# A change to a kernel

A Trainium2 kernel in raw Bass. Each change is traced through the code before it is run; then its result is given, and at the end why.

## The inputs

The reference program's inputs, by name, type and shape:

~~~text
dense_ctx: float32 [1024, 16]
ids: int32 [1024, 32]
tbl_0: float32 [125000, 64]
tbl_1: float32 [1000, 64]
tbl_2: float32 [125000, 64]
tbl_3: float32 [12500, 64]
tbl_4: float32 [125000, 64]
tbl_5: float32 [12500, 64]
tbl_6: float32 [1250, 64]
tbl_7: float32 [1000, 64]
tbl_8: float32 [12500, 64]
tbl_9: float32 [1000, 64]
tbl_10: float32 [12500, 64]
tbl_11: float32 [1000, 64]
tbl_12: float32 [12500, 64]
tbl_13: float32 [1250, 64]
tbl_14: float32 [1250, 64]
tbl_15: float32 [12500, 64]
tbl_16: float32 [12500, 64]
tbl_17: float32 [1000, 64]
tbl_18: float32 [12500, 64]
tbl_19: float32 [1250, 64]
tbl_20: float32 [1250, 64]
tbl_21: float32 [1000, 64]
tbl_22: float32 [1250, 64]
tbl_23: float32 [1250, 64]
tbl_24: float32 [1250, 64]
tbl_25: float32 [1250, 64]
tbl_26: float32 [1000, 64]
tbl_27: float32 [1000, 64]
tbl_28: float32 [1000, 64]
tbl_29: float32 [1000, 64]
tbl_30: float32 [1000, 64]
tbl_31: float32 [1000, 64]
W_top1: float32 [512, 512]
b_top1: float32 [512]
W_top2: float32 [512, 256]
b_top2: float32 [256]
W_top3: float32 [256, 1]
L0_rec_W: float32 [496, 64, 64]
~~~

## The kernel

This version passes the check below.

~~~python
import concourse.bass as bass
from concourse import mybir
from contextlib import ExitStack
FP32 = mybir.dt.float32
INT32 = mybir.dt.int32
ALU = mybir.AluOpType
ACT = mybir.ActivationFunctionType
FP32R = mybir.dt.float32r
BATCH, FIELDS, DIM, DENSE = 1024, 32, 64, 16
PAIRS = FIELDS * (FIELDS - 1) // 2
HID1, HID2 = 512, 256
PART = 128
HALF = 512
HALVES = BATCH // HALF
TILES = BATCH // PART
LEVELS = FIELDS // 2
KT = 4
O1, O2 = HID1 // PART, HID2 // PART
TURNS = [[(i, m) for m in range((i + 1) // 2, LEVELS)] for i in reversed(range(FIELDS))]
FIRST = [sum(len(t) for t in TURNS[:n]) for n in range(FIELDS + 1)]
BLOCKS = [b for t in TURNS for b in t]
NB = len(BLOCKS)
GROUP = 4
GROUPS = NB // GROUP
GROUPS_PER_KT = GROUPS // KT
CHUNK = 4
LAG = 2
AHEAD = 4
LRING, PRING, ROWRING, XRING, RAWRING = 3, 5, 5, 3, 3
def pair_row(i, j):
    return i * (2 * FIELDS - i - 1) // 2 + j - i - 1
def chunks(n):
    return (len(TURNS[n]) + CHUNK - 1) // CHUNK
CHUNKS_BEFORE = [sum(chunks(k) for k in range(n)) for n in range(FIELDS + 1)]
def prepares_after(n, k):
    return n + 1 < FIELDS and k == max(0, len(TURNS[n]) - AHEAD)
def ring_uses():
    u, of_field, of_block = 2, [0, 1], []
    for n, turn in enumerate(TURNS):
        for k in range(len(turn)):
            of_block.append(u)
            u += 1
            if prepares_after(n, k) and n + 1 > 1:
                of_field.append(u)
                u += 1
    return of_field, of_block, u
FIELD_USE, BLOCK_USE, TOP_USE = ring_uses()
USER = {**{u: ("field", n) for n, u in enumerate(FIELD_USE)}, **{u: ("block", b) for b, u in enumerate(BLOCK_USE)}}
def group_after(b):
    done = b - LAG
    return done // GROUP if done >= 0 and done % GROUP == GROUP - 1 else None
def groups_left():
    return [g for g in range(GROUPS) if GROUP * g + GROUP - 1 + LAG >= NB]
def place(b):
    g = b // GROUP
    return g // GROUPS_PER_KT, 32 * (b % GROUP) + 2 * (g % GROUPS_PER_KT)
def top1_runs(n):
    runs = {}
    for b in range(FIRST[n], FIRST[n + 1]):
        i, m = BLOCKS[b]
        part, at = place(b)
        for two in range(2):
            if 2 * m + two > i:
                runs.setdefault((part, b % GROUP, two), []).append((at + two, pair_row(i, 2 * m + two)))
    return [(part, *rows[0], len(rows)) for (part, _, _), rows in runs.items()]
def build(nc, dense_ctx, ids, tables, W_top1, b_top1, W_top2, b_top2, W_top3, W, y):
    ctx = ExitStack()
    with ctx:
        def sb(name, shape, dt=FP32):
            return ctx.enter_context(nc.sbuf_tensor(name, shape, dt))
        def sem(name):
            return ctx.enter_context(nc.semaphore(name))
        ids_sb = sb("ids_sb", [PART, TILES, FIELDS], INT32)
        dense_sb = sb("dense_sb", [PART, TILES, DENSE])
        rows = sb("rows", [PART, ROWRING, TILES, 2, DIM])
        xT = sb("xT", [PART, LEVELS, BATCH])
        xsplit = sb("xsplit", [PART, XRING, 2, BATCH], FP32R)
        wraw = sb("wraw", [PART, RAWRING, LEVELS * PART])
        wsplit = sb("wsplit", [PART, 2, LEVELS * PART], FP32R)
        prod = sb("prod", [PART, PRING, BATCH])
        w1 = sb("w1", [PART, KT, HID1])
        w1d = sb("w1d", [DENSE, HID1])
        w2 = sb("w2", [PART, O1, HID2])
        w3 = sb("w3", [PART, O2])
        b1 = sb("b1", [PART, O1])
        b2 = sb("b2", [PART, O2])
        zT = sb("zT", [PART, KT, BATCH])
        denseT = sb("denseT", [DENSE, BATCH])
        ident = sb("ident", [PART, PART])
        pick = sb("pick", [PART, 62])
        h1T, h2T = xT[:, 0:O1, :], xT[:, O1:O1 + O2, :]
        ysb = xT[0:1, O1 + O2, :]
        ring = ctx.enter_context(nc.psum_tensor("ring", [PART, LRING, HALVES, HALF], FP32))
        zacc = ctx.enter_context(nc.psum_tensor("zacc", [PART, HALVES, HALF], FP32))
        ids_in = sem("ids_in")
        dense_in = sem("dense_in")
        consts_in = sem("consts_in")
        w1_in = sem("w1_in")
        w1_zeroed = sem("w1_zeroed")
        pads_zeroed = sem("pads_zeroed")
        w_in = [sem(f"w_in{r}") for r in range(RAWRING)]
        w_high = sem("w_high")
        w_low = sem("w_low")
        rows_in = [sem(f"rows_in{r}") for r in range(ROWRING)]
        ident_zeroed = sem("ident_zeroed")
        ident_made = sem("ident_made")
        pick_zeroed = sem("pick_zeroed")
        pick_made = sem("pick_made")
        rows_twice = sem("rows_twice")
        x_transposed = sem("x_transposed")
        x_high = sem("x_high")
        x_low = sem("x_low")
        x_ready = sem("x_ready")
        dense_transposed = sem("dense_transposed")
        dense_ready = sem("dense_ready")
        left_ready = sem("left_ready")
        prod_ready = sem("prod_ready")
        groups_summed = sem("groups_summed")
        z_ready = sem("z_ready")
        h1_summed = sem("h1_summed")
        h1_ready = sem("h1_ready")
        h2_summed = sem("h2_summed")
        h2_ready = sem("h2_ready")
        y_summed = sem("y_summed")
        y_ready = sem("y_ready")
        y_out = sem("y_out")
        W1_DMAS = sum(len(top1_runs(n)) for n in range(FIELDS))
        block = ctx.enter_context(nc.Block())
        @block.sync
        def _(sp):
            sp.dma_start(ids_sb[:, :, :], ids.rearrange("(t p) f -> p t f", p=PART)).then_inc(ids_in, 16)
            for n in range(1, FIELDS):
                i = FIELDS - 1 - n
                at = DIM * (1 - i % 2)
                if n - RAWRING >= 1:
                    sp.wait_ge(w_low, CHUNKS_BEFORE[n - RAWRING + 1])
                for two in range(2):
                    sp.dma_start(
                        wraw[DIM * two:DIM * two + DIM, n % RAWRING, at:at + n * DIM].rearrange("d (p e) -> d p e", e=DIM),
                        W[pair_row(i, i + 1):pair_row(i, i + 1) + n, :, :].rearrange("p d e -> d p e"),
                    ).then_inc(w_in[n % RAWRING], 16)
                if n == 1:
                    sp.dma_start(dense_sb[:, :, :], dense_ctx.rearrange("(t p) k -> p t k", p=PART)).then_inc(dense_in, 16)
                    sp.wait_ge(w1_zeroed, 1)
                for part, partition, row, count in top1_runs(n):
                    sp.dma_start(w1[partition:partition + 2 * (count - 1) + 1:2, part, :],
                                 W_top1[row:row + 2 * GROUP * (count - 1) + 1:2 * GROUP, :]).then_inc(w1_in, 16)
            sp.dma_start(w1d[:, :], W_top1[PAIRS:PAIRS + DENSE, :]).then_inc(consts_in, 16)
            sp.dma_start(w2[:, :, :], W_top2.rearrange("(k p) n -> p k n", p=PART)).then_inc(consts_in, 16)
            sp.dma_start(w3[:, :], W_top3.rearrange("(k p) n -> p (k n)", p=PART),
                         allow_slow_non_contiguous=True).then_inc(consts_in, 16)
            sp.dma_start(b1[:, :], b_top1.rearrange("(k p) -> p k", p=PART),
                         allow_slow_non_contiguous=True).then_inc(consts_in, 16)
            sp.dma_start(b2[:, :], b_top2.rearrange("(k p) -> p k", p=PART),
                         allow_slow_non_contiguous=True).then_inc(consts_in, 16)
            sp.wait_ge(y_ready, 1)
            sp.dma_start(y.rearrange("b n -> n b"), ysb).then_inc(y_out, 16)
            sp.wait_ge(y_out, 16)
        @block.gpsimd
        def _(pool):
            nc.gpsimd.memset(ident[:, :], 0.0).then_inc(ident_zeroed, 1)
            pool.wait_ge(ident_zeroed, 1)
            nc.gpsimd.affine_select(out=ident[:, :], in_=ident[:, :], compare_op=ALU.not_equal, fill=1.0,
                                    base=0, pattern=[[-1, PART]], channel_multiplier=1).then_inc(ident_made, 1)
            pool.wait_ge(ids_in, 16)
            for n in range(FIELDS):
                f = FIELDS - 1 - n
                if n >= ROWRING:
                    pool.wait_ge(x_transposed, n - ROWRING + 1)
                for t in range(TILES):
                    nc.gpsimd.indirect_dma_start(
                        rows[:, n % ROWRING, t, 0, :], None, tables[f][:, :],
                        bass.IndirectOffsetOnAxis(ap=ids_sb[:, t, f:f + 1], axis=0),
                    ).then_inc(rows_in[n % ROWRING], 16)
        @block.tensor
        def _(pe):
            def wait_ring(u):
                if u < LRING:
                    return
                kind, k = USER[u - LRING]
                if kind == "block":
                    pe.wait_ge(prod_ready, k + 1)
                else:
                    pe.wait_ge(x_low, k + 1)
                    pe.wait_ge(x_ready, k + 1)
            def transpose_field(n):
                u = FIELD_USE[n]
                pe.wait_ge(rows_twice, n + 1)
                wait_ring(u)
                for t in range(TILES):
                    at = PART * (t % (TILES // HALVES))
                    last = nc.tensor.transpose(ring[:, u % LRING, t // (TILES // HALVES), at:at + PART],
                                               rows[:, n % ROWRING, t, :, :].rearrange("p a d -> p (a d)"), ident[:, :])
                last.then_inc(x_transposed, 1)
            def sum_group(g):
                part, k = g // GROUPS_PER_KT, g % GROUPS_PER_KT
                pe.wait_ge(prod_ready, GROUP * g + GROUP)
                if k == 0 and part > 0:
                    pe.wait_ge(z_ready, part)
                for h in range(HALVES):
                    for q in range(GROUP):
                        last = nc.tensor.matmul(zacc[32 * q:32 * q + 32, h, :], pick[:, 30 - 2 * k:62 - 2 * k],
                                                prod[:, (GROUP * g + q) % PRING, HALF * h:HALF * h + HALF],
                                                start=(k == 0), stop=(k == GROUPS_PER_KT - 1), skip_group_check=True)
                last.then_inc(groups_summed, 1)
            pe.wait_ge(ident_made, 1)
            pe.wait_ge(dense_in, 16)
            for t in range(TILES):
                at = PART * (t % (TILES // HALVES))
                last = nc.tensor.transpose(zacc[0:DENSE, t // (TILES // HALVES), at:at + PART], dense_sb[:, t, :], ident[:, :])
            last.then_inc(dense_transposed, 1)
            transpose_field(0)
            transpose_field(1)
            pe.wait_ge(dense_ready, 1)
            pe.wait_ge(pads_zeroed, 1)
            pe.wait_ge(pick_made, 2)
            for n, turn in enumerate(TURNS):
                if turn:
                    pe.wait_ge(x_low, n + 1)
                for k in range(len(turn)):
                    b = FIRST[n] + k
                    u = BLOCK_USE[b]
                    if k % CHUNK == 0:
                        pe.wait_ge(w_low, CHUNKS_BEFORE[n] + k // CHUNK + 1)
                    wait_ring(u)
                    for part in range(2):
                        for h in range(HALVES):
                            last = nc.tensor.matmul(ring[:, u % LRING, h, :], wsplit[:, n % 2, PART * k:PART * k + PART],
                                                    xsplit[:, n % XRING, 1 - part, HALF * h:HALF * h + HALF],
                                                    start=(part == 0), stop=(part == 1))
                    last.then_inc(left_ready, 1)
                    if prepares_after(n, k) and n + 1 > 1:
                        transpose_field(n + 1)
                    g = group_after(b)
                    if g is not None:
                        sum_group(g)
            for g in groups_left():
                sum_group(g)
            pe.wait_ge(prod_ready, NB)
            pe.wait_ge(w1_in, 16 * W1_DMAS)
            pe.wait_ge(consts_in, 16 * 5)
            for o in range(O1):
                cols = slice(PART * o, PART * o + PART)
                if o >= LRING:
                    pe.wait_ge(h1_ready, o - LRING + 1)
                for h in range(HALVES):
                    at = slice(HALF * h, HALF * h + HALF)
                    nc.tensor.matmul(ring[:, o % LRING, h, :], w1d[:, cols], denseT[:, at], start=True, stop=False)
                    for k in range(KT):
                        if o == 0 and h == 0:
                            pe.wait_ge(z_ready, k + 1)
                        last = nc.tensor.matmul(ring[:, o % LRING, h, :], w1[:, k, cols], zT[:, k, at],
                                                start=False, stop=(k == KT - 1))
                last.then_inc(h1_summed, 1)
            for o in range(O2):
                for h in range(HALVES):
                    for k in range(O1):
                        if o == 0 and h == 0:
                            pe.wait_ge(h1_ready, max(k, 1) + 1)
                        last = nc.tensor.matmul(ring[:, (O1 + o) % LRING, h, :], w2[:, k, PART * o:PART * o + PART],
                                                h1T[:, k, HALF * h:HALF * h + HALF], start=(k == 0), stop=(k == O1 - 1))
                last.then_inc(h2_summed, 1)
            for k in range(O2):
                pe.wait_ge(h2_ready, k + 1)
                for h in range(HALVES):
                    last = nc.tensor.matmul(ring[0:1, (O1 + O2) % LRING, h, :], w3[:, k:k + 1],
                                            h2T[:, k, HALF * h:HALF * h + HALF], start=(k == 0), stop=(k == O2 - 1))
            last.then_inc(y_summed, 1)
        @block.vector
        def _(dve):
            nc.vector.memset(pick[:, :], 0.0).then_inc(pick_zeroed, 1)
            nc.vector.memset(wsplit[:, 1, 0:DIM].bitcast(FP32), 0.0).then_inc(pads_zeroed, 1)
            nc.vector.memset(w1[:, :, :], 0.0).then_inc(w1_zeroed, 1)
            dve.wait_ge(pick_zeroed, 1)
            nc.vector.memset(pick[0:DIM, 30:31], 1.0).then_inc(pick_made, 1)
            nc.vector.memset(pick[DIM:PART, 31:32], 1.0).then_inc(pick_made, 1)
            def weights_low(n, c):
                dve.wait_ge(w_high, n)
                i = FIELDS - 1 - n
                first = DIM * (1 - i % 2) if c == 0 else PART * CHUNK * c
                cols = slice(first, PART * min(len(TURNS[n]), CHUNK * (c + 1)))
                nc.vector.tensor_tensor(wsplit[DIM:PART, n % 2, cols], wraw[DIM:PART, n % RAWRING, cols],
                                        wsplit[DIM:PART, n % 2, cols].bitcast(FP32), ALU.subtract).then_inc(w_low, 1)
            def field_low(n):
                dve.wait_ge(x_high, n + 1)
                dve.wait_ge(x_ready, n + 1)
                u = FIELD_USE[n]
                nc.vector.tensor_tensor(xsplit[:, n % XRING, 1, :], ring[:, u % LRING, :, :].rearrange("p h c -> p (h c)"),
                                        xsplit[:, n % XRING, 0, :].bitcast(FP32), ALU.subtract).then_inc(x_low, 1)
            weights_low(1, 0)
            field_low(0)
            field_low(1)
            for n, turn in enumerate(TURNS):
                for k, (i, m) in enumerate(turn):
                    b = FIRST[n] + k
                    u = BLOCK_USE[b]
                    dve.wait_ge(left_ready, b + 1)
                    if k == 0:
                        dve.wait_ge(x_ready, n + 1)
                    if b >= PRING:
                        dve.wait_ge(groups_summed, (b - PRING) // GROUP + 1)
                    nc.vector.tensor_tensor(prod[:, b % PRING, :], ring[:, u % LRING, :, :].rearrange("p h c -> p (h c)"),
                                            xT[:, m, :], ALU.mult).then_inc(prod_ready, 1)
                    if n + 1 < FIELDS:
                        for c in range(chunks(n + 1)):
                            if k == min(CHUNK * c, len(turn) - 1):
                                weights_low(n + 1, c)
                    if n + 1 < FIELDS and n + 1 > 1 and k == min(max(0, len(turn) - AHEAD) + 1, len(turn) - 1):
                        field_low(n + 1)
        @block.scalar
        def _(act):
            def copy_rows(n):
                act.wait_ge(rows_in[n % ROWRING], 16 * TILES * (n // ROWRING + 1))
                nc.scalar.copy(rows[:, n % ROWRING, :, 1, :], rows[:, n % ROWRING, :, 0, :]).then_inc(rows_twice, 1)
            def copy_field(n):
                u = FIELD_USE[n]
                act.wait_ge(x_transposed, n + 1)
                if n >= XRING:
                    act.wait_ge(left_ready, FIRST[n - XRING + 1])
                flat = ring[:, u % LRING, :, :].rearrange("p h c -> p (h c)")
                nc.scalar.copy(xsplit[:, n % XRING, 0, :], flat).then_inc(x_high, 1)
                f = FIELDS - 1 - n
                half = slice(DIM * (f % 2), DIM * (f % 2) + DIM)
                nc.scalar.copy(xT[half, f // 2, :], flat[half, :]).then_inc(x_ready, 1)
            def weights_high(n):
                i = FIELDS - 1 - n
                act.wait_ge(w_in[n % RAWRING], 32 * ((n - 1) // RAWRING + 1 if n % RAWRING else n // RAWRING))
                if n > 2:
                    act.wait_ge(left_ready, FIRST[n - 1])
                cols = slice(DIM * (1 - i % 2), PART * len(TURNS[n]))
                nc.scalar.copy(wsplit[:, n % 2, cols], wraw[:, n % RAWRING, cols]).then_inc(w_high, 1)
            def copy_part(g):
                part = g // GROUPS_PER_KT
                act.wait_ge(groups_summed, g + 1)
                nc.scalar.copy(zT[:, part, :], zacc[:, :, :].rearrange("p h c -> p (h c)")).then_inc(z_ready, 1)
            weights_high(1)
            act.wait_ge(dense_transposed, 1)
            nc.scalar.copy(denseT[:, :], zacc[0:DENSE, :, :].rearrange("p h c -> p (h c)")).then_inc(dense_ready, 1)
            copy_rows(0)
            copy_field(0)
            copy_rows(1)
            copy_field(1)
            for n, turn in enumerate(TURNS):
                if turn and n + 1 < FIELDS:
                    weights_high(n + 1)
                    copy_rows(n + 1)
                for k in range(len(turn)):
                    if prepares_after(n, k) and n + 1 > 1:
                        copy_field(n + 1)
                    g = group_after(FIRST[n] + k)
                    if g is not None and g % GROUPS_PER_KT == GROUPS_PER_KT - 1:
                        copy_part(g)
            copy_part(GROUPS - 1)
            act.wait_ge(consts_in, 16 * 5)
            for o in range(O1):
                act.wait_ge(h1_summed, o + 1)
                nc.scalar.activation(h1T[:, o, :], ring[:, o % LRING, :, :].rearrange("p h c -> p (h c)"), ACT.Relu,
                                     bias=b1[:, o:o + 1]).then_inc(h1_ready, 1)
            for o in range(O2):
                act.wait_ge(h2_summed, o + 1)
                nc.scalar.activation(h2T[:, o, :], ring[:, (O1 + o) % LRING, :, :].rearrange("p h c -> p (h c)"), ACT.Relu,
                                     bias=b2[:, o:o + 1]).then_inc(h2_ready, 1)
            act.wait_ge(y_summed, 1)
            nc.scalar.copy(ysb, ring[0:1, (O1 + O2) % LRING, :, :].rearrange("p h c -> p (h c)")).then_inc(y_ready, 1)
TABLES = [f"tbl_{f}" for f in range(FIELDS)]
INPUTS = ["dense_ctx", "ids", *TABLES, "W_top1", "b_top1", "W_top2", "b_top2", "W_top3", "L0_rec_W"]
def kernel(**inputs):
    import numpy as np
    import concourse.bacc as bacc
    from concourse.bass_utils import run_bass_kernel_spmd
    nc = bacc.Bacc("TRN2", target_bir_lowering=False, num_devices=1)
    arrays, aps = {}, {}
    for name in INPUTS:
        a = np.ascontiguousarray(inputs[name])
        arrays[f"in_{name}"] = a
        aps[name] = nc.dram_tensor(f"in_{name}", a.shape, mybir.dt.from_np(a.dtype), kind="ExternalInput").ap()
    y = nc.dram_tensor("out_y", (BATCH, 1), FP32, kind="ExternalOutput").ap()
    build(nc, aps["dense_ctx"], aps["ids"], [aps[t] for t in TABLES], aps["W_top1"], aps["b_top1"],
          aps["W_top2"], aps["b_top2"], aps["W_top3"], aps["L0_rec_W"], y)
    r = run_bass_kernel_spmd(nc, [arrays], core_ids=[0])
    return r.results[0]["out_y"]
~~~

## The check

Each version is built for the chip and then run in the instruction-level simulator with its race detector on. The run must end, and the outputs must be finite and agree with the reference within bounds. A version can fail by a data race, a semaphore race, a deadlock, NaN or inf, wrong values, a read of memory that it has not written, or a refusal by the build. The simulator fills memory that was never written with NaN and refuses most reads of bytes that still belong to an earlier tile. The race detector takes semaphore waits and drains, with what follows from them, as order. Queue order serves between TensorE's matmuls and transposes, except in the row-tile case below; on another engine it does not order a compute instruction's write after an earlier compute instruction's read, whatever the distance. It also counts as data races, when nothing orders them, two engines on one PSUM bank and 32-partition quadrant, reads included; two matmuls from different row tiles of one tiling mode into one bank and quadrant; and two Pool instructions in which different Q7 cores both read or both write the same 16 partitions, the cores being counted from each operand's start partition. A wait on an engine's compute instruction covers its earlier compute instructions. Most reads of SBUF or PSUM bytes last written under another tensor's name are refused, padding included.

## Change 1, to the kernel above

~~~diff
--- before.py
+++ after.py
@@ -24,31 +24,37 @@
 GROUPS = NB // GROUP
 GROUPS_PER_KT = GROUPS // KT
 CHUNK = 4
-LAG = 2
+LAG = 3
+POOL_FROM = 18
 AHEAD = 4
-LRING, PRING, ROWRING, XRING, RAWRING = 3, 5, 5, 3, 3
+LRING, PRING, ROWRING, XRING, RAWRING = 3, 8, 4, 3, 2
 def pair_row(i, j):
     return i * (2 * FIELDS - i - 1) // 2 + j - i - 1
 def chunks(n):
     return (len(TURNS[n]) + CHUNK - 1) // CHUNK
+def weights_chunk(n, c, size=CHUNK):
+    first = DIM * (n % 2) if c == 0 else PART * size * c
+    return slice(first, PART * min(len(TURNS[n]), size * (c + 1)))
 CHUNKS_BEFORE = [sum(chunks(k) for k in range(n)) for n in range(FIELDS + 1)]
-def prepares_after(n, k):
-    return n + 1 < FIELDS and k == max(0, len(TURNS[n]) - AHEAD)
+def group_after(b):
+    done = b - LAG
+    return done // GROUP if done >= 0 and done % GROUP == GROUP - 1 else None
+def prepared_after(n):
+    late = max(0, len(TURNS[n]) - AHEAD)
+    return max([k for k in range(late + 1) if group_after(FIRST[n] + k) is not None][-1:] or [late])
+PREPARED_AFTER = [None] + [prepared_after(n) for n in range(1, FIELDS - 1)] + [None]
 def ring_uses():
     u, of_field, of_block = 2, [0, 1], []
     for n, turn in enumerate(TURNS):
         for k in range(len(turn)):
             of_block.append(u)
             u += 1
-            if prepares_after(n, k) and n + 1 > 1:
+            if k == PREPARED_AFTER[n]:
                 of_field.append(u)
                 u += 1
     return of_field, of_block, u
 FIELD_USE, BLOCK_USE, TOP_USE = ring_uses()
 USER = {**{u: ("field", n) for n, u in enumerate(FIELD_USE)}, **{u: ("block", b) for b, u in enumerate(BLOCK_USE)}}
-def group_after(b):
-    done = b - LAG
-    return done // GROUP if done >= 0 and done % GROUP == GROUP - 1 else None
 def groups_left():
     return [g for g in range(GROUPS) if GROUP * g + GROUP - 1 + LAG >= NB]
 def place(b):
@@ -101,6 +107,7 @@
         w_in = [sem(f"w_in{r}") for r in range(RAWRING)]
         w_high = sem("w_high")
         w_low = sem("w_low")
+        w_low_pool = sem("w_low_pool")
         rows_in = [sem(f"rows_in{r}") for r in range(ROWRING)]
         ident_zeroed = sem("ident_zeroed")
         ident_made = sem("ident_made")
@@ -132,8 +139,11 @@
             for n in range(1, FIELDS):
                 i = FIELDS - 1 - n
                 at = DIM * (1 - i % 2)
-                if n - RAWRING >= 1:
-                    sp.wait_ge(w_low, CHUNKS_BEFORE[n - RAWRING + 1])
+                old = n - RAWRING
+                if old >= POOL_FROM:
+                    sp.wait_ge(w_low_pool, old - POOL_FROM + 1)
+                elif old >= 1:
+                    sp.wait_ge(w_low, CHUNKS_BEFORE[old + 1])
                 for two in range(2):
                     sp.dma_start(
                         wraw[DIM * two:DIM * two + DIM, n % RAWRING, at:at + n * DIM].rearrange("d (p e) -> d p e", e=DIM),
@@ -163,8 +173,15 @@
             nc.gpsimd.affine_select(out=ident[:, :], in_=ident[:, :], compare_op=ALU.not_equal, fill=1.0,
                                     base=0, pattern=[[-1, PART]], channel_multiplier=1).then_inc(ident_made, 1)
             pool.wait_ge(ids_in, 16)
+            def weights_low(n):
+                pool.wait_ge(w_high, n)
+                cols = weights_chunk(n, 0, LEVELS)
+                nc.gpsimd.tensor_tensor(wsplit[DIM:PART, n % 2, cols], wraw[DIM:PART, n % RAWRING, cols],
+                                        wsplit[DIM:PART, n % 2, cols].bitcast(FP32), ALU.subtract).then_inc(w_low_pool, 1)
             for n in range(FIELDS):
                 f = FIELDS - 1 - n
+                if n - ROWRING >= POOL_FROM:
+                    weights_low(n - ROWRING)
                 if n >= ROWRING:
                     pool.wait_ge(x_transposed, n - ROWRING + 1)
                 for t in range(TILES):
@@ -172,6 +189,8 @@
                         rows[:, n % ROWRING, t, 0, :], None, tables[f][:, :],
                         bass.IndirectOffsetOnAxis(ap=ids_sb[:, t, f:f + 1], axis=0),
                     ).then_inc(rows_in[n % ROWRING], 16)
+            for n in range(FIELDS - ROWRING, FIELDS):
+                weights_low(n)
         @block.tensor
         def _(pe):
             def wait_ring(u):
@@ -220,7 +239,9 @@
                 for k in range(len(turn)):
                     b = FIRST[n] + k
                     u = BLOCK_USE[b]
-                    if k % CHUNK == 0:
+                    if n >= POOL_FROM and k == 0:
+                        pe.wait_ge(w_low_pool, n - POOL_FROM + 1)
+                    if n < POOL_FROM and k % CHUNK == 0:
                         pe.wait_ge(w_low, CHUNKS_BEFORE[n] + k // CHUNK + 1)
                     wait_ring(u)
                     for part in range(2):
@@ -229,7 +250,7 @@
                                                     xsplit[:, n % XRING, 1 - part, HALF * h:HALF * h + HALF],
                                                     start=(part == 0), stop=(part == 1))
                     last.then_inc(left_ready, 1)
-                    if prepares_after(n, k) and n + 1 > 1:
+                    if k == PREPARED_AFTER[n]:
                         transpose_field(n + 1)
                     g = group_after(b)
                     if g is not None:
@@ -276,9 +297,7 @@
             nc.vector.memset(pick[DIM:PART, 31:32], 1.0).then_inc(pick_made, 1)
             def weights_low(n, c):
                 dve.wait_ge(w_high, n)
-                i = FIELDS - 1 - n
-                first = DIM * (1 - i % 2) if c == 0 else PART * CHUNK * c
-                cols = slice(first, PART * min(len(TURNS[n]), CHUNK * (c + 1)))
+                cols = weights_chunk(n, c)
                 nc.vector.tensor_tensor(wsplit[DIM:PART, n % 2, cols], wraw[DIM:PART, n % RAWRING, cols],
                                         wsplit[DIM:PART, n % 2, cols].bitcast(FP32), ALU.subtract).then_inc(w_low, 1)
             def field_low(n):
@@ -301,11 +320,11 @@
                         dve.wait_ge(groups_summed, (b - PRING) // GROUP + 1)
                     nc.vector.tensor_tensor(prod[:, b % PRING, :], ring[:, u % LRING, :, :].rearrange("p h c -> p (h c)"),
                                             xT[:, m, :], ALU.mult).then_inc(prod_ready, 1)
-                    if n + 1 < FIELDS:
+                    if n + 1 < POOL_FROM:
                         for c in range(chunks(n + 1)):
                             if k == min(CHUNK * c, len(turn) - 1):
                                 weights_low(n + 1, c)
-                    if n + 1 < FIELDS and n + 1 > 1 and k == min(max(0, len(turn) - AHEAD) + 1, len(turn) - 1):
+                    if k == PREPARED_AFTER[n]:
                         field_low(n + 1)
         @block.scalar
         def _(act):
@@ -324,7 +343,7 @@
                 nc.scalar.copy(xT[half, f // 2, :], flat[half, :]).then_inc(x_ready, 1)
             def weights_high(n):
                 i = FIELDS - 1 - n
-                act.wait_ge(w_in[n % RAWRING], 32 * ((n - 1) // RAWRING + 1 if n % RAWRING else n // RAWRING))
+                act.wait_ge(w_in[n % RAWRING], 32 * ((n - 1) // RAWRING + 1))
                 if n > 2:
                     act.wait_ge(left_ready, FIRST[n - 1])
                 cols = slice(DIM * (1 - i % 2), PART * len(TURNS[n]))
@@ -345,7 +364,7 @@
                     weights_high(n + 1)
                     copy_rows(n + 1)
                 for k in range(len(turn)):
-                    if prepares_after(n, k) and n + 1 > 1:
+                    if k == PREPARED_AFTER[n]:
                         copy_field(n + 1)
                     g = group_after(FIRST[n] + k)
                     if g is not None and g % GROUPS_PER_KT == GROUPS_PER_KT - 1:
~~~

### Trace

1. The hunks, in order.
- Constants: `LAG` 2→3, `POOL_FROM` 18, `PRING` 5→8, `ROWRING` 5→4, `RAWRING` 3→2. New `weights_chunk`. `PREPARED_AFTER` replaces `prepares_after` and feeds `FIELD_USE` and `BLOCK_USE` (slots of `ring`).
- New semaphore `w_low_pool`.
- SP: the wait before refilling `wraw` uses `w_low` or `w_low_pool`.
- Pool: `weights_low(n)` for n ≥ 18 reads `wraw` and `wsplit`, writes `wsplit[64:128]`.
- PE: weight wait split by n; `transpose_field` moved.
- DVE: `weights_low` only for n < 18; `field_low` moved one block earlier.
- ACT: new `w_in` count; `copy_field` moved.

2. Space per partition. `rows` 20480→16384 bytes, `wraw` 24576→16384, `prod` 20480→32768. The sum is −4096 −8192 +12288 = 0. PSUM shapes are untouched.

3. Schedule numbers. `len(TURNS[n])` = (n+1)//2, so NB = 2·(1+…+15)+16 = 256. `group_after(b)` fires for b%4 == 2, b ≥ 6, giving g with b = 4g+6.
- n=1: late 0, result 0.
- n=9: FIRST 20, late 1, blocks 20 and 21 do not fire, result 1.
- n=18: FIRST 81, late 5, blocks 82 and 86 fire, result 5.
- n=30: FIRST 225, late 11, k = 1, 5, 9 fire, result 9.
Each turn 1..30 gets exactly one k inside the turn, and `ring_uses`, PE, DVE and ACT test the same `k == PREPARED_AFTER[n]`. Fields 2..31 are each prepared once. `groups_left`: g=62 gives 254 < 256, g=63 gives 258, so only 63 remains, and `copy_part(GROUPS - 1)` serves it; g = 15, 31, 47 are copied at b = 66, 130, 194.

4. Does the new `w_in` count match the DMAs? Two DMAs of 16 per n. n=1: slot 1, 32. n=2: slot 0, 32·(1//2+1) = 32. n=3: 64, second fill of slot 1. n=4: 64, second fill of slot 0. n=31: 32·16, the sixteenth odd n. Could fill n+2 inflate the count early? SP issues it only after the low pass of n, which follows `w_high` n, which follows ACT's `w_in` wait. Each wait value is met by one set of increments.

5. Is `wraw` slot n%2 refilled too early? Readers of `old = n-2` are `weights_high(old)` and the low pass, and the low pass begins with `wait_ge(w_high, n)`. For old = 17, `CHUNKS_BEFORE[18]` is the full DVE count, since `n + 1 < POOL_FROM` covers turns 2..17 and turn 1 is done up front. For old = 18 the wait is `w_low_pool` ≥ 1; for old = 29 it is 12, the twelfth Pool pass (18..29). Both readers lie behind SP's wait.

6. Pool counts and columns. The loop issues `weights_low` for n−4 = 18..27, the tail 28..31: fourteen increments, and PE's last wait is 31−18+1 = 14. `weights_chunk(18, 0, 16)` is 0:1152 and the DMA wrote 0:18·64 = 1152. For n=31 it is 64:2048 and the DMA wrote 64:64+1984. `DIM * (n % 2)` equals the old `DIM * (1 - i % 2)` since i = 31−n. The zero pad in `wsplit[:, 1, 0:DIM]` is never overwritten. Every byte read was written under its own name, by the DMA or by `weights_high`.

7. Legality. All three Pool operands are in SBUF, which the Trainium skill's "GPSIMD Engine Reference" allows, PSUM being the barred memory. Whether Pool may write float32r, the Trainium skill does not say; this stays open.

8. Pool neighbours. That page warns that consecutive Pool instructions are no barrier between Q7 cores.
- `weights_low(n)` against `weights_low(n-1)`: all operands start at partition 64, so the same core meets the same partitions.
- Against `weights_low(n-2)` on the same slot: `w_low_pool` → SP → `w_in` → ACT → `w_high` orders them.
- Against `affine_select` (start partition 0): `ident_made` → PE → `left_ready` → `weights_high(18)` → `w_high`.
- Against the gathers: no wait lies between them. They touch `ids_sb` and `rows`, different bytes, and are DMAs. Whether the index read counts under the core rule is not decided by the printed lines.

9. `wsplit` slot reuse. `weights_high(n)` waits `left_ready` ≥ FIRST[n−1], the end of turn n−2, whose first matmul waited `w_low_pool`. PE reads turn n only after `pe.wait_ge(w_low_pool, n - POOL_FROM + 1)`, and one instruction covers the whole turn, so a wait at k == 0 suffices.

10. `rows` with four slots. Gather n waits `x_transposed` ≥ n−3, the transpose of field n−4, the same slot. That transpose followed `rows_twice`, which followed ACT's wait on `rows_in`, so both the bytes and the count 128·(n//4+1) are protected.

11. `prod` with eight slots. Block 8 overwrites slot 0 after `groups_summed` ≥ 1; block 255 overwrites block 247 (group 61) after ≥ 62. Can this lock? Group g is issued after block 4g+6 and needs `prod_ready` 4g+4, while DVE first needs group g at block 4g+8. PE reaches it using products no later than 4g+5.

12. A cycle through Pool? `weights_low(18)` sits behind gather 21, which needs `x_transposed` ≥ 18, the transpose of field 17, issued in turn 16. It then needs `w_high` 18, issued by ACT at the start of turn 17 after `left_ready` ≥ FIRST[17] and a fill that needed `w_low` of turn 16. PE first needs the result at turn 18. Gather 22 follows it and is needed by `copy_rows(22)` in turn 21. Every edge points to an earlier turn.

13. The moved field preparation, n=18, k=5, b=86. PE: block 86, then the transpose with `wait_ring` on block 84's product, then `sum_group(20)` needing `prod_ready` 84. ACT: `copy_field(19)` after `x_transposed` 20 and `left_ready` ≥ FIRST[17], which frees `xsplit` slot 1 from turn 16. DVE: product 86, then `field_low(19)` after `x_high` and `x_ready`, so ACT and DVE never share those banks. Block 89 takes the field's slot after `x_low` and `x_ready` 20. ACT writes `xT[.., 6]` (f=12) while turn 18 reads m ≥ 7; in general turn n−1 starts at f//2+1. For `zacc`, `copy_part(15)` stands at b=66 and `sum_group(16)` at b=70 waits `z_ready` 1, and ACT reaches it with only earlier PE work.

14. Weighing. Counts, slots and columns agree, no cycle appears, and the arithmetic is the same subtraction on another engine. The riskiest new access is Pool's read and write of `wsplit[DIM:PART, n % 2, cols]`, closed by `pool.wait_ge(w_high, n)` before it and the PE and SP waits on `w_low_pool` after it. Two open points remain, the float32r output on Pool and the core rule against the gathers; neither is shown to fail by the printed lines. The version is expected to pass.

Verdict before the run: it passes the check (chance of passing: 76 in 100).

### Result

The version failed with a data race.

~~~text
RaceCondition: Serialization hazard (Pool instruction with Q7 core 4 reading SBUF partitions 64-79 then Pool instruction with Q7 core 0 reading SBUF partitions 64-79): the earlier instruction completes at semaphore $111 >= 768 and engine Pool has only waited for $111 >= 640 when the current instruction issues; two Q7 cores both reading, or both writing, the same 16 SBUF partitions at the same time can corrupt data and hang the Pool engine (seen on trn2 hardware). Make the Pool engine wait for the earlier instruction's completion before it issues the current one.
Earlier instruction:
I-918 :  PL DMACopy out=[dt.float32@rows_set+896:[[4096, 128], [1, 64]]] in=[dt.float32@in_tbl_11_set:[[64, 1000], [1, 64]], dt.int32@ids_sb_set+235:[[256, 128], [1, 1]], R[Pool_last_index_916]] queue=qPoolDynamic mode=Copy oob_is_err=True cce_op=AluOpType.bypass single_packet=False ant_dge_precooked=False  update:S[rows_in0]+=16
Current instruction:
I-945 :  PL TensorTensor wait:S[w_high]>=18 out=[dt.float32r@wsplit_set+262144:[[4096, 64], [1, 1152]]] in=[dt.float32@wraw_set+262144:[[4096, 64], [1, 1152]], dt.float32@wsplit_set+262144:[[4096, 64], [1, 1152]]] op=AluOpType.subtract  update:S[w_low_pool]++1
~~~

## Trying a fix

Step 8 left this open against the gathers, as step 14 repeats. `I-918` is field 20's last gather: table 11, `ids_sb` offset 7·32+11 = 235, slot 0, count 128·6 = 768. `I-945` is `weights_low(18)`. Cores count from partition 0 in one, 64 in the other; Pool knows only 640, field 16. The repair must order gathers before each pass, and each pass before later gathers, where the cores clash likewise.

~~~diff
--- before.py
+++ after.py
@@ -175,8 +175,11 @@
             pool.wait_ge(ids_in, 16)
             def weights_low(n):
+                for k in range(n, min(n + ROWRING, FIELDS)):
+                    pool.wait_ge(rows_in[k % ROWRING], 16 * TILES * (k // ROWRING + 1))
                 pool.wait_ge(w_high, n)
                 cols = weights_chunk(n, 0, LEVELS)
                 nc.gpsimd.tensor_tensor(wsplit[DIM:PART, n % 2, cols], wraw[DIM:PART, n % RAWRING, cols],
                                         wsplit[DIM:PART, n % 2, cols].bitcast(FP32), ALU.subtract).then_inc(w_low_pool, 1)
+                pool.wait_ge(w_low_pool, n - POOL_FROM + 1)
             for n in range(FIELDS):
                 f = FIELDS - 1 - n
~~~

Before `weights_low(n)` the newest gathers are fields n to n+3, one per slot, so four full counts cover every gather; in the tail the range stops at 31. The wait after the pass covers the reverse order. No lock appears: these gathers are already issued, and later increments on `rows_in` follow Pool's waits. The remaining risk is a fault hidden by this one, such as the values of Pool's float32r output. Chance of passing: 88 in 100.

The patched version passed the check.

The run confirms the order in the simulator; the patched version was not run on a chip. The patch cures the fault in both directions and keeps `POOL_FROM` at 18. It gives up the overlap of each Pool subtraction with the gathers before and after it. Some order is surplus: in the tail, the passes for 28 to 31 start at one partition, so the waits on `w_low_pool` between them guard no gather. No run tested the waits before the pass, or the wait after it, alone.

## Why change 1 failed

The check's description gives the rule: two Pool instructions in which different Q7 cores both read, or both write, the same 16 partitions must be ordered, with the cores counted from each operand's start, whatever the bytes. The message reports corruption and hangs on trn2.

The first kernel was safe because the subtraction ran on DVE, and every Pool operand, `ids_sb[:, t, f:f + 1]` included, started at partition 0. No wait between gathers and the subtraction was needed there.

The trace in hindsight. Step 8 reached the pair and let it go: "no wait lies between them. They touch `ids_sb` and `rows`, different bytes, and are DMAs." It left open whether the index read counts. The check's rule speaks of Pool instructions and of partitions, not bytes, and `nc.gpsimd.indirect_dma_start` has an SBUF read operand that starts at 0, against `DIM:PART` starting at 64. Step 12 had already placed `weights_low(18)` behind gather 21, with waits reaching only field 17.

Step 14 named the Pool access to `wsplit` as the riskiest, but called it closed by waits that do not order it against the gathers, and said of the open points "neither is shown to fail", though an unordered pair was established. The float32r output of step 7 stands unchanged in the patched version, which passes. Step 1's "moved one block earlier" for `field_low` does not hold in every turn (turn 30 goes from k=12 to k=9), which has no part in the failure.

To carry over. When a compute instruction moves to Pool, compare the start partitions of its operands with those of every Pool instruction that may be in flight beside it, the index operand of indirect DMAs included, by partition and core rather than by bytes. Where different cores would both read, or both write, the same 16 partitions, Pool's waits or an explicit Pool drain must cover the completion of the earlier instruction before the later one issues, whichever of the two comes first.
